# Reordered tail of the last three batches, with new PSUM banks and waits for the expert up-projections

A Trainium2 kernel in raw Bass, reviewed for correctness before it was run.

## The reference

~~~python
import numpy as np
import jax
import jax.numpy as jnp
def _softmax(x, axis=-1):
    return jax.nn.softmax(x, axis=axis)
def _gelu(x):
    return jax.nn.gelu(x, approximate=True)
def _silu(x):
    return jax.nn.silu(x)
def _sigmoid(x):
    return jax.nn.sigmoid(x)
def _layernorm(x, axis=-1, eps=1e-05):
    m = jnp.mean(x, axis=axis, keepdims=True)
    v = jnp.var(x, axis=axis, keepdims=True)
    return (x - m) / jnp.sqrt(v + eps)
def _scatter_add(tgt, idx, src, axis=0):
    return tgt.at[idx].add(src)
def _segment_sum(src, seg, n):
    return jax.ops.segment_sum(src, seg, n)
kernel_name = 'mk_seq_postln_d1_jaxref_r4_98ecc4'
def setup_inputs(seed: int=0):
    np.random.seed(seed)
    _w = jnp.asarray
    def _L0_attn_setup():
        import jax, jax.numpy as jnp
        import numpy as np
        B, T, H = (4, 512, 512)
        def _wkv(time_decay, time_first, k, v):
            td = -jnp.exp(time_decay.astype(jnp.float32))
            tf = time_first.astype(jnp.float32)
            kT = jnp.swapaxes(k, 0, 1).astype(jnp.float32)
            vT = jnp.swapaxes(v, 0, 1).astype(jnp.float32)
            bd = (k.shape[0], k.shape[2])
            init = (jnp.zeros(bd, jnp.float32), jnp.zeros(bd, jnp.float32), jnp.full(bd, -1e+38, jnp.float32))
            def step(carry, kv_t):
                num, den, mx = carry
                kt, vt = kv_t
                mfo = jnp.maximum(mx, kt + tf)
                e1 = jnp.exp(mx - mfo)
                e2 = jnp.exp(kt + tf - mfo)
                out = (e1 * num + e2 * vt) / (e1 * den + e2)
                mfs = jnp.maximum(mx + td, kt)
                e1s = jnp.exp(mx + td - mfs)
                e2s = jnp.exp(kt - mfs)
                return ((e1s * num + e2s * vt, e1s * den + e2s, mfs), out)
            _, outT = jax.lax.scan(step, init, (kT, vT))
            return jnp.swapaxes(outT, 0, 1).astype(k.dtype)
        key = jax.random.key(seed)
        ks = jax.random.split(key, 10)
        s = 0.02
        return {'hidden': jax.random.normal(ks[0], (B, T, H), jnp.float32), 'time_decay': jax.random.normal(ks[1], (H,), jnp.float32), 'time_first': jax.random.normal(ks[2], (H,), jnp.float32), 'time_mix_key': jax.random.uniform(ks[3], (1, 1, H), jnp.float32), 'time_mix_value': jax.random.uniform(ks[4], (1, 1, H), jnp.float32), 'time_mix_receptance': jax.random.uniform(ks[5], (1, 1, H), jnp.float32), 'Wk': jax.random.normal(ks[6], (H, H), jnp.float32) * s, 'Wv': jax.random.normal(ks[7], (H, H), jnp.float32) * s, 'Wr': jax.random.normal(ks[8], (H, H), jnp.float32) * s, 'Wo': jax.random.normal(ks[9], (H, H), jnp.float32) * s}
    _L0_attn_in = _L0_attn_setup()
    def _L0_ffn_setup():
        import jax, jax.numpy as jnp
        import numpy as np
        H = 512
        E = 8
        K = 2
        I = 16
        key = jax.random.key(seed)
        k1, k2, k3, k4 = jax.random.split(key, 4)
        B, T = (2, 1024)
        x = jax.random.normal(k1, (B, T, H), dtype=jnp.float32)
        router_w = jax.random.normal(k2, (E, H), dtype=jnp.float32) / np.sqrt(H)
        down_w = jax.random.normal(k3, (E, I, H), dtype=jnp.float32) / np.sqrt(H)
        up_w = jax.random.normal(k4, (E, H, I), dtype=jnp.float32) / np.sqrt(I)
        return {'x': x, 'router_w': router_w, 'down_w': down_w, 'up_w': up_w}
    _L0_ffn_in = _L0_ffn_setup()
    _d = {'L0_attn_hidden': _L0_attn_in['hidden'], 'L0_attn_time_decay': _L0_attn_in['time_decay'], 'L0_attn_time_first': _L0_attn_in['time_first'], 'L0_attn_time_mix_key': _L0_attn_in['time_mix_key'], 'L0_attn_time_mix_value': _L0_attn_in['time_mix_value'], 'L0_attn_time_mix_receptance': _L0_attn_in['time_mix_receptance'], 'L0_attn_Wk': _L0_attn_in['Wk'], 'L0_attn_Wv': _L0_attn_in['Wv'], 'L0_attn_Wr': _L0_attn_in['Wr'], 'L0_attn_Wo': _L0_attn_in['Wo'], 'L0_ffn_router_w': _L0_ffn_in['router_w'], 'L0_ffn_down_w': _L0_ffn_in['down_w'], 'L0_ffn_up_w': _L0_ffn_in['up_w']}
    _x0 = _d['L0_attn_hidden']
    _d['L0_attn_hidden'] = jax.random.normal(jax.random.fold_in(jax.random.key(seed), 1), (8, 512, 512), dtype=_x0.dtype)
    del _x0
    return _d
def reference(L0_attn_hidden, L0_attn_time_decay, L0_attn_time_first, L0_attn_time_mix_key, L0_attn_time_mix_value, L0_attn_time_mix_receptance, L0_attn_Wk, L0_attn_Wv, L0_attn_Wr, L0_attn_Wo, L0_ffn_router_w, L0_ffn_down_w, L0_ffn_up_w):
    def _L0_attn_ref(hidden, time_decay, time_first, time_mix_key, time_mix_value, time_mix_receptance, Wk, Wv, Wr, Wo):
        import jax, jax.numpy as jnp
        import numpy as np
        B, T, H = (4, 512, 512)
        def _wkv(time_decay, time_first, k, v):
            td = -jnp.exp(time_decay.astype(jnp.float32))
            tf = time_first.astype(jnp.float32)
            kT = jnp.swapaxes(k, 0, 1).astype(jnp.float32)
            vT = jnp.swapaxes(v, 0, 1).astype(jnp.float32)
            bd = (k.shape[0], k.shape[2])
            init = (jnp.zeros(bd, jnp.float32), jnp.zeros(bd, jnp.float32), jnp.full(bd, -1e+38, jnp.float32))
            def step(carry, kv_t):
                num, den, mx = carry
                kt, vt = kv_t
                mfo = jnp.maximum(mx, kt + tf)
                e1 = jnp.exp(mx - mfo)
                e2 = jnp.exp(kt + tf - mfo)
                out = (e1 * num + e2 * vt) / (e1 * den + e2)
                mfs = jnp.maximum(mx + td, kt)
                e1s = jnp.exp(mx + td - mfs)
                e2s = jnp.exp(kt - mfs)
                return ((e1s * num + e2s * vt, e1s * den + e2s, mfs), out)
            _, outT = jax.lax.scan(step, init, (kT, vT))
            return jnp.swapaxes(outT, 0, 1).astype(k.dtype)
        shifted = jnp.pad(hidden, ((0, 0), (1, 0), (0, 0)))[:, :-1]
        key = hidden * time_mix_key + shifted * (1.0 - time_mix_key)
        value = hidden * time_mix_value + shifted * (1.0 - time_mix_value)
        rec = hidden * time_mix_receptance + shifted * (1.0 - time_mix_receptance)
        k = key @ Wk
        v = value @ Wv
        r = jax.nn.sigmoid(rec @ Wr)
        rwkv = _wkv(time_decay, time_first, k, v)
        return r * rwkv @ Wo
    def _L0_ffn_ref(x, router_w, down_w, up_w):
        import jax, jax.numpy as jnp
        import numpy as np
        H = 512
        E = 8
        K = 2
        I = 16
        logits = jnp.einsum('bth,eh->bte', x, router_w)
        weights = jax.nn.softmax(logits, axis=-1)
        top_w, top_idx = jax.lax.top_k(weights, K)
        topk_mask = jnp.sum(jax.nn.one_hot(top_idx, E, dtype=x.dtype), axis=-2)
        gate = weights * topk_mask
        h = jnp.einsum('bth,eih->beti', x, down_w)
        a = jax.nn.silu(h)
        expert_out = jnp.einsum('beti,ehi->beth', a, up_w)
        out = jnp.einsum('beth,bte->bth', expert_out, gate)
        return out
    x = L0_attn_hidden
    x = _layernorm(x + _L0_attn_ref(x, L0_attn_time_decay, L0_attn_time_first, L0_attn_time_mix_key, L0_attn_time_mix_value, L0_attn_time_mix_receptance, L0_attn_Wk, L0_attn_Wv, L0_attn_Wr, L0_attn_Wo), axis=-1)
    x = _layernorm(x + _L0_ffn_ref(x, L0_ffn_router_w, L0_ffn_down_w, L0_ffn_up_w), axis=-1)
    return x
_drawn_inputs = setup_inputs
def setup_inputs(seed=0):
    import zlib
    import numpy as np
    out = dict(_drawn_inputs(seed))
    spreads = {}
    factors = {'L0_attn_time_mix_key': 4.851,
     'L0_attn_time_mix_receptance': 5.471,
     'L0_attn_Wk': 3.529,
     'L0_attn_Wr': 3.493,
     'L0_attn_time_first': 3.13}
    for name, (base, spread) in spreads.items():
        noise = np.random.default_rng([zlib.crc32(name.encode()), seed]).standard_normal(out[name].shape)
        drawn = base * np.exp(spread * noise) if base else spread * noise
        out[name] = jnp.asarray(drawn.astype(out[name].dtype))
    for name, factor in factors.items():
        out[name] = (out[name] * factor).astype(out[name].dtype)
    return out
~~~

## The kernel before

This version passed the check below.

Parts that the change does not touch are left out, as marked.

~~~python
import math
from contextlib import ExitStack
import concourse.bass as bass
from concourse import mybir
F32 = mybir.dt.float32
F32R = mybir.dt.float32r
ALU = mybir.AluOpType
ACT = mybir.ActivationFunctionType
AX = mybir.AxisListType
NB, T, H = 8, 512, 512
C = H // 128
NT = T // 128
E, I = 8, 16
EI = E * I
HD = EI + E
U = NB * C
LAST = NB - 1
NEG = -1e38
EPS = 1e-5
NKT = 4
NRW = 8
CLIP = 22.0
E_CLIP = math.exp(-CLIP)
TABLES = "natural_log_exp_and_others"
def rwkv_moe_postln(nc, x, xt, vec, wk, wv, wr, wo, dr, up, tri, out):
    with ExitStack() as ctx:
        def sb(name, shape, dt=F32):
            return ctx.enter_context(nc.sbuf_tensor(name, shape, dt))
        def bank(name):
            return ctx.enter_context(nc.psum_tensor(name, [128, 512], F32))
        def sem(name):
            return ctx.enter_context(nc.semaphore(name))
        WKH, WKL = sb("WKH", [128, C, H], F32R), sb("WKL", [128, C, H], F32R)
        WVH, WVL = sb("WVH", [128, C, H], F32R), sb("WVL", [128, C, H], F32R)
        WRH, WRL = sb("WRH", [128, C, H], F32R), sb("WRL", [128, C, H], F32R)
        WO = sb("WO", [128, C, H])
        DR = sb("DR", [128, C, HD])
        UP = sb("UP", [128, H])
        IDN = sb("IDN", [128, 128])
        TRI = sb("TRI", [128, E * E])
        VEC = sb("VEC", [128, 5, C])
        CST = sb("CST", [128, 4, C])
        XT = sb("XT", [128, C, T + 1])
        XN = [sb(f"XN{i}", [128, NT, H]) for i in range(2)]
        D = sb("D", [128, C, T])
        KT = [sb(f"KT{i}", [128, T]) for i in range(NKT)]
        KH, KL = sb("KH", [128, C, T], F32R), sb("KL", [128, C, T], F32R)
        VH, VL = sb("VH", [128, C, T], F32R), sb("VL", [128, C, T], F32R)
        RH, RL = sb("RH", [128, C, T], F32R), sb("RL", [128, C, T], F32R)
        M = sb("M", [128, T + 1])
        EX = [sb(f"EX{i}", [128, 2, T]) for i in range(2)]
        NUM, DEN = sb("NUM", [128, T + 1]), sb("DEN", [128, T + 1])
        NU, DQ = sb("NU", [128, T]), sb("DQ", [128, T])
        SCR = sb("SCR", [128, C, T])
        RW = [sb(f"RW{i}", [128, T]) for i in range(NRW)]
        X1T = sb("X1T", [128, C, T])
        HS = [sb(f"HS{i}", [128, NT, HD]) for i in range(2)]
        AGT = sb("AGT", [128, T])
        GS = sb("GS", [128, 3, NT * E])
        GM = sb("GM", [128, 3, NT])
        SUM1, SQ1, LV1, RS1, NM1 = (sb(n + "1", [128, 3 * NT]) for n in ("SUM", "SQ", "LV", "RS", "NM"))
        ST, MV = sb("ST", [128, 7, 6]), sb("MV", [128, 7, 2])
        SUM2, SQ2, LV2, RS2, NM2 = (sb(n + "2", [128, 3 * NT]) for n in ("SUM", "SQ", "LV", "RS", "NM"))
        PK = [bank("PK0"), bank("PK1")]
        PV, PR = bank("PV"), bank("PR")
        PP, PH, PT, PU = bank("PP"), bank("PH"), bank("PT"), bank("PU")
        TD, NTD, CC, QB = (CST[:, i, :] for i in range(4))
        JUNK = SCR[:, 3, :]
# ... lines 69 to 82 left out
        STEPS = [(b, 0, NT) for b in range(LAST)] + [(LAST, 0, NT // 2), (LAST, NT // 2, NT)]
# ... lines 84 to 87 left out
        class Part:
            def __init__(self, k):
                self.b, lo, hi = STEPS[k]
                self.tiles, self.n = range(NT * self.b + lo, NT * self.b + hi), hi - lo
                tail = self.b == LAST
                x = SCR if tail else X1T
                hs = spare[:, 0:NT * HD].rearrange("p (n h) -> p n h", n=NT) if tail else HS[self.b % 2]
                gs = spare[:, 640:736].rearrange("p (i e) -> p i e", i=3) if tail else GS
                gm = spare[:, 768:780].rearrange("p (i n) -> p i n", i=3) if tail else GM
                self.s1, self.s2 = (x[:, i, EI * lo:EI * hi] for i in range(2))
                self.gt, self.eq = (x[:, 2 if tail else 1, o + E * E * lo:o + E * E * hi] for o in (0, 256))
                self.hs = hs[:, lo:hi, :]
                self.gs = [gs[:, i, E * lo:E * hi] for i in range(3)]
                self.gm = [gm[:, i, lo:hi] for i in range(3)]
                self.agt = (DQ if tail else AGT)[:, 128 * lo:128 * hi]
                self.turned_at = ((PK[0], PH)[lo // 2] if tail else PU)[:, 0:128 * (hi - lo)]
            def tiled(self, a):
                return a.rearrange("p (n h) -> p n h", n=self.n)
        PARTS = [Part(k) for k in range(len(STEPS))]
        def tail_bank(t, *banks):
            return banks[t % NT][:, :]
        def projected_at(t):
            return tail_bank(t, PP, PT, PK[0], PH) if t // NT == LAST else PP[:, :]
        def turned_at(t):
            return tail_bank(t, PK[1], PV, PK[1], PV) if t // NT == LAST else PT[:, :]
        def x1t_at(t):
            b, n = divmod(t, NT)
            if b == LAST:
                return D[:, :, 128 * n:128 * n + 128]
            return X1T[:, 2 + t % 2, :].rearrange("p (c t) -> p c t", c=C)
        def hidden_at(t):
            return ((PR, PP)[t % 2] if t // NT == LAST else PH)[:, 0:HD]
        def up_at(t):
            if t // NT == LAST:
                return tail_bank(t, PT, PU, PK[1], PV)
            return tail_bank(t, PU, PR, PP, PU) if t // NT == LAST - 1 else PU[:, :]
        MEASURED = [NT * (LAST - 2) + 3, NT * (LAST - 1) + 1, NT * (LAST - 1) + 3, NT * LAST + 1, NT * LAST + 3]
        MEASURED1 = [NT * LAST + 1, NT * LAST + 3]
        def squared(t, measured):
            return t + 1 - sum(m <= t for m in measured)
        def hs_at(t):
            p = PARTS[step_of(t)]
            return p.hs[:, t - p.tiles[0], :]
        def sems(names):
            return {n: sem("s_" + n) for n in names.split()}
        q = sems("vec ws00 ws01 ws02 ws10 ws11 ws12 ws20 ws21 ws22 wo dr up tri out0 out1 out2 out3 xt0 xt1 xt2 xt3 xn0 xn1 xn2 xn3 xm0 xm1 xm2 xm3 "
                 "cm idn etd td cc hw lwk lw z0 d0 "
                 "d kt hi lo k v r kc vc rc m w rl eb ea eq den p num bb c e rr t g ln f rw "
                 "wo_ res st1 mv1 sq1 lv1 rs1 nm1 nrp tr x1t h hc gx gm gd gr gs gw gt ge gq ga gk gg "
                 "sa se sl sg sh agd agt agc up_ res2 st2 mv2 sq2 lv2 rs2 nm2 nrm2")
        block = ctx.enter_context(nc.Block())
        SLOTS = range(U)
        def tiles_of(s):
            if s < C:
                return []
            if s < C * LAST:
                return [s - C]
            return list(range(NT * (LAST - 1), NT * LAST))[2 * (s - C * LAST):2 * (s - C * LAST) + 2]
        def batch(b):
            return 0 <= b < NB
        def gated(s):
            if s == U - 1:
                return LAST - 1
            return s // C - 2 if s % C == 1 and batch(s // C - 2) else None
        @block.sync
        def _(eng):
            def load_xt(b, c):
                if b:
                    eng.wait_ge(q["kt"], 3 * C * (b - 1) + 2 * C + c + 1)
                eng.dma_start(XT[:, c, 1:T + 1], xt[b, 128 * c:128 * c + 128, :]).then_inc(q[f"xt{c}"], 16)
            def load_xn(b, n):
                if b == LAST:
                    eng.wait_ge(q["kt"], 3 * C * NB)
                    eng.dma_start(XT[:, n, 1:T + 1], x[b, 128 * n:128 * n + 128, :]).then_inc(q[f"xt{n}"], 16)
                    return
# ... lines 163 to 192 left out
            for b in range(1, LAST):
# ... lines 194 to 197 left out
                for c in range(C):
                    if b + 2 <= LAST:
                        load_xt(b + 2, c)
                    elif b == LAST - 1:
                        load_xn(LAST, c)
                for n in range(2, NT if b >= 2 else 0):
                    store(b - 2, n)
                for n in range(2, NT if b >= 2 else 0):
                    load_xn(b, n)
            for b in range(LAST - 2, NB):
                for n in range(NT):
                    store(b, n)
            for n in range(NT):
                eng.wait_ge(q[f"out{n}"], 16 * NB)
        @block.tensor
        def _(eng):
# ... lines 214 to 240 left out
            def key(u):
                if u >= 2:
                    eng.wait_ge(q["num"], u - 1)
                last = split(PK[u % 2], (WKH, WKL), KH, KL, u, 0, "kc") if u >= C else whole(PK[u % 2], X1T, u, 0)
                last.then_inc(q["k"], 1)
            def value(u):
# ... lines 247 to 249 left out
            def rec(u):
                eng.wait_ge(q["rw"], u)
                last = split(PR, (WRH, WRL), RH, RL, u, 2, "rc") if u >= C else whole(PR, XN[1], u, 2)
                last.then_inc(q["r"], 1)
            def projected(t, chunks):
# ... lines 255 to 259 left out
            def project(t):
# ... lines 261 to 265 left out
                else:
                    eng.wait_ge(q["res"], t)
                projected(t, range(C)).then_inc(q["wo_"], 1)
            def project_most(t):
                n = t % NT
                eng.wait_ge(q["rw"], U - 1)
                if n == 0:
                    eng.wait_ge(q["res"], NT * LAST)
                elif n == 1:
                    eng.wait_ge(q["x1t"], NT * LAST)
                elif n == 2:
                    eng.wait_ge(q["num"], U - 1)
                else:
                    eng.wait_ge(q["hc"], NT * LAST)
                projected(t, range(C - 1))
            def project_rest(t):
                eng.wait_ge(q["rw"], U)
                projected(t, range(C - 1, C)).then_inc(q["wo_"], 1)
            def turn(t):
                b, n = divmod(t, NT)
                if t == 0:
                    eng.wait_ge(q["idn"], 1)
                elif b < LAST:
                    eng.wait_ge(q["x1t"], t)
                elif n == 0:
                    eng.wait_ge(q["num"], U)
                elif n == 1:
                    eng.wait_ge(q["c"], U)
                else:
# ... lines 295 to 299 left out
                last.then_inc(q["tr"], 1)
            def hidden(t):
                b, n = divmod(t, NT)
                if t == 0:
                    eng.wait_ge(q["dr"], 16)
                if b == LAST and n == 0:
                    eng.wait_ge(q["rw"], U)
                elif b == LAST and n == 1:
                    eng.wait_ge(q["res"], NT * LAST + 1)
                elif b == LAST:
                    eng.wait_ge(q["hc"], t - 1)
                elif t:
                    eng.wait_ge(q["hc"], t)
                eng.wait_ge(q["x1t"], t + 1)
                for c in range(C):
                    last = eng.matmul(hidden_at(t), x1t_at(t)[:, c, :], DR[:, c, :],
                                      start=(c == 0), stop=(c == C - 1))
                last.then_inc(q["h"], 1)
            def ffn_turn(k):
                p = PARTS[k]
                eng.wait_ge(q["agd"], k + 1)
                if p.b == LAST:
                    eng.wait_ge(q["res"], NT * LAST + 3 + k - LAST)
                else:
                    eng.wait_ge(q["res2"], NT * k)
                for n in range(p.n):
                    o = slice(128 * n, 128 * n + 128)
                    last = eng.transpose(p.turned_at[:, o], p.s2[:, o], IDN[:, :])
                last.then_inc(q["agt"], 1)
            def ffn_up(t):
                b, n = divmod(t, NT)
                k = step_of(t)
                o = 128 * (t - PARTS[k].tiles[0])
                if t == 0:
                    eng.wait_ge(q["up"], 16)
                eng.wait_ge(q["agc"], k + 1)
                if b == LAST and n == 0:
                    eng.wait_ge(q["res"], t + 2)
                elif b == LAST and n >= 2:
                    eng.wait_ge(q["x1t"], t + 1)
                elif b == LAST - 1 and 0 < n < NT - 1:
                    eng.wait_ge(q["hc"], NT * LAST + 2 + n)
                elif b == LAST - 1 and n:
                    eng.wait_ge(q["res2"], t - 2)
                else:
                    eng.wait_ge(q["res2"], t)
                eng.matmul(up_at(t), PARTS[k].agt[:, o:o + 128], UP[:, :],
                           start=True, stop=True).then_inc(q["up_"], 1)
            eng.wait_ge(q["z0"], 1)
            for _ in range(5):
                eng.matmul(PP[:, :], RW[0][:, 0:128], RW[0][:, :], start=True, stop=True)
            key(0)
            key(1)
            value(0)
            for s in SLOTS:
                b, j = divmod(s, C)
                t2, t3 = NT * (b - 2), NT * (b - 3)
                now, past = tiles_of(s), tiles_of(s - 1)
                if 0 < s < U - 1:
                    key(s + 1)
                if j == 3 and s < U - 1 and batch(b - 2):
                    ffn_up(t2 + 1)
                if j == 0 and batch(b - 3):
                    ffn_up(t3 + 3)
                if j == 0:
                    for t in now[:1]:
                        project(t)
                rec(s)
                if j == 2 and batch(b - 2):
                    ffn_turn(b - 2)
                for t in past[:1]:
                    turn(t)
                for t in now[:1] if j else []:
                    project(t)
                if j == 3 and s < U - 1 and batch(b - 2):
                    ffn_up(t2 + 2)
                for t in past[1:]:
                    turn(t)
                if j == 0:
                    value(s + 1)
                for t in past[:1]:
                    hidden(t)
                if j and s < U - 1:
                    value(s + 1)
                for t in past[1:] if s < U - 2 else []:
                    hidden(t)
                for t in now[1:]:
                    project(t)
                if j == 2 and s < U - 2 and batch(b - 2):
                    ffn_up(t2)
            t5, t6, t7 = (NT * (LAST - i) for i in (2, 1, 0))
            project_most(t7)
            hidden(t6 + 3)
            project_most(t7 + 1)
            ffn_up(t5)
            project_most(t7 + 2)
            project_most(t7 + 3)
            for n in range(NT):
                project_rest(t7 + n)
            ffn_up(t5 + 1)
            for n in range(2):
                turn(t7 + n)
            hidden(t7)
            turn(t7 + 2)
            hidden(t7 + 1)
            turn(t7 + 3)
            ffn_up(t5 + 2)
            hidden(t7 + 2)
            hidden(t7 + 3)
            ffn_up(t5 + 3)
            ffn_turn(LAST - 1)
            ffn_turn(LAST)
            for t in range(t6, t7):
                ffn_up(t)
            ffn_turn(LAST + 1)
            for t in range(t7, NT * NB):
                ffn_up(t)
        @block.scalar
        def _(eng):
            eng.preload_act_table_set(TABLES)
            def act(s, *a, **k):
                eng.activation(*a, **k).then_inc(q[s], 1)
            def decay_gates(u):
                j, w, ex = u % C, PK[u % 2], EX[u % 2]
                eng.wait_ge(q["w"], u + 1)
                if u >= 2:
                    eng.wait_ge(q["num"], u - 1)
                    eng.wait_ge(q["bb"], u - 1)
                    eng.wait_ge(q["e"], u - 1)
                if u == 0:
                    eng.wait_ge(q["cc"], 2)
                act("rl", ex[:, 0, :], w[:, :], ACT.Relu, scale=-1.0)
                act("rl", ex[:, 1, :], w[:, :], ACT.Relu, bias=QB[:, j:j + 1], scale=-1.0)
                act("rl", w[:, :], w[:, :], ACT.Relu)
            def decay_exps(u):
                w, ex = PK[u % 2], EX[u % 2]
                eng.wait_ge(q["rl"], 3 * u + 1)
                act("eb", ex[:, 0, :], ex[:, 0, :], ACT.Exp, scale=-1.0)
                eng.wait_ge(q["rl"], 3 * u + 3)
                act("ea", w[:, :], w[:, :], ACT.Exp, scale=-1.0)
                act("eq", ex[:, 1, :], ex[:, 1, :], ACT.Exp, bias=CLIP, scale=-1.0)
            def receptance(u):
                eng.wait_ge(q["r"], u + 1)
                act("rr", PR[:, :], PR[:, :], ACT.Relu, bias=CLIP)
                eng.wait_ge(q["rr"], u + 1)
                act("t", PR[:, :], PR[:, :], ACT.Exp, scale=-1.0)
            def log_g(u):
                eng.wait_ge(q["g"], u + 1)
                act("ln", PR[:, :], PR[:, :], ACT.Ln, scale=math.exp(CLIP))
            def factor(u):
                eng.wait_ge(q["ln"], u + 1)
                act("f", PR[:, :], PR[:, :], ACT.Exp, scale=-1.0)
            def highs(b, which, chunks=range(C)):
                high, done, freed = ((KH, "k", "kc"), (VH, "v", "vc"), (RH, "r", "rc"))[which]
                for c in chunks:
                    eng.wait_ge(q["kt"], C * (3 * b + which) + c + 1)
                    if b > 1 and c < C - 1:
                        eng.wait_ge(q[freed], (C - 1) * (b - 2) + c + 1)
                    elif b > 1:
                        eng.wait_ge(q[done], C * b)
                    act("hi", high[:, c, :], full(b, which, c), ACT.Copy)
            def spread(t):
                if t in MEASURED1:
                    i = MEASURED1.index(t)
                    eng.wait_ge(q["mv1"], i + 1)
                    act("lv1", LV1[:, col(t)], MV[:, 5 + i, 1:2], ACT.Ln, bias=EPS)
                else:
                    eng.wait_ge(q["res"], t + 1)
                    act("sq1", JUNK, xn_at(t), ACT.Square, bias=SUM1[:, col(t)], scale=-float(H),
                        accum_out=SQ1[:, col(t)])
# ... lines 470 to 472 left out
                act("rs1", RS1[:, col(t)], LV1[:, col(t)], ACT.Exp, scale=-0.5)
            def spread2(t):
                if t in MEASURED:
                    i = MEASURED.index(t)
# ... lines 477 to 485 left out
                act("rs2", RS2[:, col(t)], LV2[:, col(t)], ACT.Exp, scale=-0.5)
            def turned(t):
                eng.wait_ge(q["tr"], t + 1)
                if t == NT * LAST:
                    eng.wait_ge(q["lo"], 3 * C * LAST)
                elif 2 <= t < NT * LAST:
                    eng.wait_ge(q["h"], t - 1)
                act("x1t", x1t_at(t), turned_at(t).rearrange("p (c t) -> p c t", c=C), ACT.Copy)
            def hidden_copy(t):
                eng.wait_ge(q["h"], t + 1)
                act("hc", hs_at(t), hidden_at(t), ACT.Copy)
            def ffn_in(k):
                p = PARTS[k]
                eng.wait_ge(q["hc"], p.tiles[-1] + 1)
# ... lines 500 to 508 left out
                act("sg", p.s1, p.s1, ACT.Exp, scale=-1.0)
            def ffn_out(k):
                p = PARTS[k]
                eng.wait_ge(q["agt"], k + 1)
# ... lines 513 to 524 left out
            for s in SLOTS:
# ... lines 526 to 529 left out
                for t in past[1:]:
                    spread(t)
                if j == 0 and batch(b - 3):
                    spread2(t3 + 2)
                if j == 3 and s < U - 1 and batch(b - 2):
                    spread2(t2)
                if j == 2 and batch(b + 1):
                    highs(b + 1, 0)
                if j == 3 and batch(b + 1):
                    highs(b + 1, 1)
                if k is not None and s < U - 1:
                    ffn_in(k)
                if j == 2 and batch(b - 2):
                    ffn_out(b - 2)
                receptance(s)
                if s == U - 1:
                    hidden_copy(NT * LAST - 1)
                for t in past[:1]:
                    turned(t)
                if j == 3 and b and batch(b + 1):
                    highs(b + 1, 2, range(2))
                if s < U - 1:
                    decay_gates(s + 1)
                log_g(s)
                factor(s)
                if j == 3 and b and batch(b + 1):
                    highs(b + 1, 2, range(2, C))
                for t in past[1:]:
                    turned(t)
                if s < U - 1:
                    decay_exps(s + 1)
                if s < 2:
                    high_weights(s + 1)
                for t in past[:1]:
                    hidden_copy(t)
                if j == 0 and batch(b - 3):
                    spread2(t3 + 3)
                if j == 3 and s < U - 1 and batch(b - 2):
                    spread2(t2 + 1)
                for t in now[:1]:
                    spread(t)
                if s == 3:
                    highs(1, 2)
                for t in past[1:] if s < U - 2 else []:
                    hidden_copy(t)
            t5, t6, t7 = (NT * (LAST - i) for i in (2, 1, 0))
            ffn_in(LAST - 1)
            spread2(t5)
            for n in range(NT):
                spread(t7 + n)
            for n in range(2):
                turned(t7 + n)
            hidden_copy(t7)
            turned(t7 + 2)
            hidden_copy(t7 + 1)
            turned(t7 + 3)
            ffn_in(LAST)
            hidden_copy(t7 + 2)
            hidden_copy(t7 + 3)
            spread2(t5 + 1)
            ffn_in(LAST + 1)
            ffn_out(LAST - 1)
            spread2(t5 + 2)
            ffn_out(LAST)
            spread2(t5 + 3)
            spread2(t6)
            spread2(t6 + 1)
            ffn_out(LAST + 1)
            spread2(t6 + 2)
            spread2(t6 + 3)
            for n in range(NT):
                spread2(t7 + n)
        @block.vector
        def _(eng):
            def scan_max(u):
                j = u % C
                eng.wait_ge(q["k"], u + 1)
                eng.wait_ge(q["w"], u)
                eng.tensor_tensor_scan(M[:, 1:T + 1], TD[:, j:j + 1].to_broadcast([128, T]), PK[u % 2][:, :], NEG,
                                       ALU.add, ALU.max).then_inc(q["m"], 1)
            def lead(u):
                j, pk = u % C, PK[u % 2]
                eng.wait_ge(q["m"], u + 1)
                eng.scalar_tensor_tensor(out=pk[:, :], in0=pk[:, :], scalar=NTD[:, j:j + 1],
                                         in1=M[:, 0:T], op0=ALU.add, op1=ALU.subtract).then_inc(q["w"], 1)
            def scan_den(u):
                eng.wait_ge(q["eb"], u + 1)
                eng.wait_ge(q["ea"], u + 1)
                eng.wait_ge(q["e"], u)
                eng.tensor_tensor_scan(DEN[:, 1:T + 1], PK[u % 2][:, :], EX[u % 2][:, 0, :], 0.0, ALU.mult, ALU.add)\
                   .then_inc(q["den"], 1)
            def value_kept(u):
                b = EX[u % 2][:, 0, :]
                eng.wait_ge(q["v"], u + 1)
                eng.wait_ge(q["den"], u + 1)
                eng.tensor_tensor(b, b, PV[:, :], ALU.mult).then_inc(q["p"], 1)
            def value_now(u):
                eng.wait_ge(q["eq"], u + 1)
                eng.wait_ge(q["p"], u + 1)
                eng.tensor_tensor(PV[:, :], EX[u % 2][:, 1, :], PV[:, :], ALU.mult).then_inc(q["bb"], 1)
            def scan_num(u):
                eng.wait_ge(q["p"], u + 1)
                eng.wait_ge(q["c"], u)
                eng.tensor_tensor_scan(NUM[:, 1:T + 1], PK[u % 2][:, :], EX[u % 2][:, 0, :], 0.0, ALU.mult, ALU.add)\
                   .then_inc(q["num"], 1)
            def numerator(u):
# ... lines 636 to 639 left out
            def gate(u):
                eng.wait_ge(q["e"], u + 1)
                eng.wait_ge(q["t"], u + 1)
                eng.scalar_tensor_tensor(out=PR[:, :], in0=PR[:, :], scalar=E_CLIP, in1=DQ[:, :],
                                         op0=ALU.add, op1=ALU.mult).then_inc(q["g"], 1)
            def weigh(u):
                eng.wait_ge(q["f"], u + 1)
                eng.wait_ge(q["c"], u + 1)
                if u >= NRW:
                    eng.wait_ge(q["wo_"], NT * ((u - NRW) // C + 1))
                eng.tensor_tensor(RW[u % NRW][:, :], NU[:, :], PR[:, :], ALU.mult).then_inc(q["rw"], 1)
            def mix(b, which, c):
                if b:
# ... lines 653 to 661 left out
            def mixes(b, which, *chunks):
                if batch(b):
                    for c in chunks:
                        mix(b, which, c)
            def residual(t):
                b, n = divmod(t, NT)
                if b == LAST:
                    eng.wait_ge(q[f"xt{n}"], 16 * (NB + 1))
                else:
                    eng.wait_ge(q[f"x{'nm'[b % 2]}{n}"], 16 * (b // 2 + 1))
                eng.wait_ge(q["wo_"], t + 1)
                eng.scalar_tensor_tensor(out=xn_at(t), in0=projected_at(t), scalar=1.0, in1=xn_at(t), op0=ALU.mult,
                                         op1=ALU.add, accum_out=SUM1[:, col(t)]).then_inc(q["res"], 1)
            def residual2(t):
                eng.wait_ge(q["up_"], t + 1)
                eng.scalar_tensor_tensor(out=xn_at(t), in0=up_at(t), scalar=1.0, in1=xn_at(t), op0=ALU.mult,
                                         op1=ALU.add, accum_out=SUM2[:, col(t)]).then_inc(q["res2"], 1)
            def moments(t):
                i = MEASURED1.index(t)
                eng.wait_ge(q["res"], t + 1)
                eng.bn_stats(ST[:, 5 + i, :], xn_at(t)).then_inc(q["st1"], 1)
                eng.wait_ge(q["st1"], i + 1)
# ... lines 684 to 767 left out
            for s in SLOTS:
# ... lines 769 to 777 left out
                for t in past[1:]:
                    residual(t)
                if j == 0 and batch(b - 3):
                    residual2(t3 + 3)
                if s < U - 1:
                    scan_max(s + 1)
# ... lines 784 to 790 left out
                if j == 3:
                    if s < U - 1 and batch(b - 2):
                        residual2(t2 + 1)
                    if b:
                        mixes(b + 1, 2, 0, 1)
                gate(s)
                if j == 1:
                    mixes(b + 1, 0, 3)
                if j == 2:
                    mixes(b + 1, 1, *((2,) if b else (0, 1)))
                if j == 3:
                    mixes(b + 1, 2, *((2,) if b else (0, 1, 2)))
                if s == U - 1:
                    gate_scores(LAST - 1)
                if s == 0:
                    low_weights()
                weigh(s)
                for t in now[:1]:
                    residual(t)
                if j == 0 and b:
                    mixes(b + 1, 0, 0, 1, 2)
                if j == 2:
                    mixes(b + 1, 1, *((3,) if b else (2, 3)))
                    if s < U - 2 and batch(b - 2):
                        residual2(t2)
                if j == 3:
                    mixes(b + 1, 2, 3)
                    if s < U - 1 and batch(b - 2):
                        residual2(t2 + 2)
                if k is not None and s < U - 1:
                    silu(k)
                if s < U - 2 and gated(s + 1) is not None:
                    gate_scores(gated(s + 1))
            t5, t6, t7 = (NT * (LAST - i) for i in (2, 1, 0))
            residual2(t5)
            gate_top(LAST - 1)
            silu(LAST - 1)
            residual(t7)
            residual(t7 + 1)
            moments(t7 + 1)
            residual(t7 + 2)
            residual(t7 + 3)
            moments(t7 + 3)
            residual2(t5 + 1)
            gate_scores(LAST)
            gate_top(LAST)
            residual2(t5 + 2)
            gate_scores(LAST + 1)
            silu(LAST)
            gate_top(LAST + 1)
            residual2(t5 + 3)
            residual2(t6)
            silu(LAST + 1)
            moments2(t5 + 3)
            residual2(t6 + 1)
            moments2(t6 + 1)
            residual2(t6 + 2)
            residual2(t6 + 3)
            moments2(t6 + 3)
            residual2(t7)
            residual2(t7 + 1)
            moments2(t7 + 1)
            residual2(t7 + 2)
            residual2(t7 + 3)
            moments2(t7 + 3)
        @block.gpsimd
        def _(eng):
            def difference(b, c):
                if b == 0 and c == 0:
                    eng.wait_ge(q["cm"], 1)
                eng.wait_ge(q[f"xt{c}"], 16 * (b + 1))
                if b >= 2:
                    eng.wait_ge(q["lo"], 3 * C * (b - 2) + 2 * C + c + 1)
                eng.tensor_tensor(D[:, c, :], XT[:, c, 1:T + 1], XT[:, c, 0:T], ALU.subtract).then_inc(q["d"], 1)
            def lows(b, which, chunks=range(C)):
                hi, lo = ((KH, KL), (VH, VL), (RH, RL))[which]
                for c in chunks:
                    eng.wait_ge(q["hi"], C * (3 * (b - 1) + which) + c + 1)
                    eng.tensor_tensor(lo[:, c, :], full(b, which, c), hi[:, c, :].bitcast(F32), ALU.subtract)\
                       .then_inc(q["lo"], 1)
            def denominator(u):
                eng.wait_ge(q["den"], u + 1)
                eng.wait_ge(q["eq"], u + 1)
                eng.wait_ge(q["g"], u)
                eng.tensor_tensor(DQ[:, :], DEN[:, 0:T], EX[u % 2][:, 1, :], ALU.add).then_inc(q["e"], 1)
            def normalise(t):
                i = MEASURED1.index(t) if t in MEASURED1 else None
                total, scale = (SUM1[:, col(t)], -1.0 / H) if i is None else (MV[:, 5 + i, 0:1], -1.0)
                eng.wait_ge(q["rs1"], t + 1)
# ... lines 880 to 882 left out
                eng.tensor_scalar(xn_at(t), xn_at(t), RS1[:, col(t)], NM1[:, col(t)], ALU.mult, ALU.add)\
                   .then_inc(q["nrp"], 1)
            def normalise2(t):
                i = MEASURED.index(t) if t in MEASURED else None
                total, scale = (SUM2[:, col(t)], -1.0 / H) if i is None else (MV[:, i, 0:1], -1.0)
# ... lines 888 to 901 left out
                stage, high, low = ((X1T, WKH, WKL), (XN[0], WVH, WVL), (XN[1], WRH, WRL))[i]
                eng.wait_ge(q["hw"], i + 1)
                eng.tensor_tensor(low[:, :, :], stage[:, :, :], high[:, :, :].bitcast(F32), ALU.subtract)\
                   .then_inc(q["lw"], 1)
            for s in SLOTS:
                b, j = divmod(s, C)
                t2, t3 = NT * (b - 2), NT * (b - 3)
                now, past = tiles_of(s), tiles_of(s - 1)
                denominator(s)
                for t in past[1:]:
                    normalise(t)
                if j == 0 and batch(b + 1):
                    for c in range(C):
                        difference(b + 1, c)
                if s == 1:
                    low_weights(1)
                if j == 0 and batch(b - 3):
                    normalise2(t3 + 2)
                    normalise2(t3 + 3)
                if j == 2 and batch(b + 1):
                    lows(b + 1, 0)
                if s == 2:
                    low_weights(2)
                if j == 3 and batch(b + 1):
                    lows(b + 1, 1)
                if j == 3 and batch(b - 2):
                    if s < U - 1:
                        normalise2(t2)
                        normalise2(t2 + 1)
                if j == 3 and batch(b + 1):
                    lows(b + 1, 2)
                for t in now[:1]:
                    normalise(t)
            t5, t6, t7 = (NT * (LAST - i) for i in (2, 1, 0))
            normalise2(t5)
            for n in range(NT):
                normalise(t7 + n)
            for t in range(t5 + 1, NT * NB):
                normalise2(t)
def kernel(L0_attn_hidden, L0_attn_time_decay, L0_attn_time_first, L0_attn_time_mix_key,
           L0_attn_time_mix_value, L0_attn_time_mix_receptance, L0_attn_Wk, L0_attn_Wv, L0_attn_Wr,
           L0_attn_Wo, L0_ffn_router_w, L0_ffn_down_w, L0_ffn_up_w):
    import numpy as np
    import concourse.bacc as bacc
    from concourse.bass_utils import run_bass_kernel_spmd
    x = np.ascontiguousarray(L0_attn_hidden)
    rows = [np.asarray(a).reshape(C, 128) for a in
            (L0_attn_time_decay, L0_attn_time_first, L0_attn_time_mix_key, L0_attn_time_mix_value,
             L0_attn_time_mix_receptance)]
    down = np.asarray(L0_ffn_down_w).reshape(EI, H)
    arrays = {
        "x": x,
        "xt": np.ascontiguousarray(x.transpose(0, 2, 1)),
        "vec": np.ascontiguousarray(np.stack(rows).transpose(2, 0, 1)),
        "wk": np.ascontiguousarray(L0_attn_Wk),
        "wv": np.ascontiguousarray(L0_attn_Wv),
        "wr": np.ascontiguousarray(L0_attn_Wr),
        "wo": np.ascontiguousarray(L0_attn_Wo),
        "dr": np.ascontiguousarray(np.concatenate([down, np.asarray(L0_ffn_router_w)]).T),
        "up": np.ascontiguousarray(np.asarray(L0_ffn_up_w).transpose(0, 2, 1).reshape(EI, H)),
        "tri": np.broadcast_to(np.tril(np.ones((E, E), np.float32), -1).reshape(1, E * E), (128, E * E)).copy(),
    }
    nc = bacc.Bacc("TRN2", target_bir_lowering=False, num_devices=1)
    args = [nc.dram_tensor("in_" + n, a.shape, mybir.dt.from_np(a.dtype), kind="ExternalInput").ap()
            for n, a in arrays.items()]
    out = nc.dram_tensor("out_0", (NB, T, H), F32, kind="ExternalOutput").ap()
    rwkv_moe_postln(nc, *args, out)
    r = run_bass_kernel_spmd(nc, [{"in_" + n: a for n, a in arrays.items()}], core_ids=[0])
    return r.results[0]["out_0"]
~~~

## The change

The change shortens the tail after the last recurrence slot. The final batch's output projections, its first three transposes and its first router matmuls now go ahead of the leftover up-projections of batch `LAST - 2`, and the rest are interleaved with them. Those up-projections are spread over `PU`, `PT` and `PK[0]` instead of sharing `PU`, so several can be in flight before the Vector engine consumes them. The waits in `ffn_up` are extended for the new banks, and the Scalar, Vector and GPSIMD tails are reordered to match.

~~~diff
--- before.py
+++ after.py
@@ -119,9 +119,11 @@
             return ((PR, PP)[t % 2] if t // NT == LAST else PH)[:, 0:HD]
         def up_at(t):
             if t // NT == LAST:
                 return tail_bank(t, PT, PU, PK[1], PV)
-            return tail_bank(t, PU, PR, PP, PU) if t // NT == LAST - 1 else PU[:, :]
+            if t // NT == LAST - 1:
+                return tail_bank(t, PU, PR, PP, PU)
+            return tail_bank(t, PU, PT, PK[0], PU) if t // NT == LAST - 2 else PU[:, :]
         MEASURED = [NT * (LAST - 2) + 3, NT * (LAST - 1) + 1, NT * (LAST - 1) + 3, NT * LAST + 1, NT * LAST + 3]
         MEASURED1 = [NT * LAST + 1, NT * LAST + 3]
         def squared(t, measured):
             return t + 1 - sum(m <= t for m in measured)
@@ -338,9 +340,11 @@
                 elif b == LAST and n >= 2:
                     eng.wait_ge(q["x1t"], t + 1)
                 elif b == LAST - 1 and 0 < n < NT - 1:
                     eng.wait_ge(q["hc"], NT * LAST + 2 + n)
-                elif b == LAST - 1 and n:
+                elif b == LAST - 2 and 0 < n < NT - 1:
+                    eng.wait_ge(q["res"], NT * LAST + 1 + n)
+                elif b >= LAST - 2 and n:
                     eng.wait_ge(q["res2"], t - 2)
                 else:
                     eng.wait_ge(q["res2"], t)
                 eng.matmul(up_at(t), PARTS[k].agt[:, o:o + 128], UP[:, :],
@@ -390,22 +394,24 @@
             t5, t6, t7 = (NT * (LAST - i) for i in (2, 1, 0))
             project_most(t7)
             hidden(t6 + 3)
             project_most(t7 + 1)
-            ffn_up(t5)
+            project_rest(t7)
+            project_rest(t7 + 1)
             project_most(t7 + 2)
+            project_rest(t7 + 2)
+            turn(t7)
             project_most(t7 + 3)
-            for n in range(NT):
-                project_rest(t7 + n)
-            ffn_up(t5 + 1)
-            for n in range(2):
-                turn(t7 + n)
+            project_rest(t7 + 3)
+            turn(t7 + 1)
             hidden(t7)
             turn(t7 + 2)
+            ffn_up(t5)
             hidden(t7 + 1)
+            ffn_up(t5 + 1)
             turn(t7 + 3)
+            hidden(t7 + 2)
             ffn_up(t5 + 2)
-            hidden(t7 + 2)
             hidden(t7 + 3)
             ffn_up(t5 + 3)
             ffn_turn(LAST - 1)
             ffn_turn(LAST)
@@ -573,33 +579,31 @@
                 for t in past[1:] if s < U - 2 else []:
                     hidden_copy(t)
             t5, t6, t7 = (NT * (LAST - i) for i in (2, 1, 0))
             ffn_in(LAST - 1)
-            spread2(t5)
-            for n in range(NT):
-                spread(t7 + n)
-            for n in range(2):
-                turned(t7 + n)
+            spread(t7)
+            spread(t7 + 1)
+            turned(t7)
+            spread(t7 + 2)
+            turned(t7 + 1)
             hidden_copy(t7)
+            spread(t7 + 3)
             turned(t7 + 2)
             hidden_copy(t7 + 1)
             turned(t7 + 3)
+            hidden_copy(t7 + 2)
             ffn_in(LAST)
-            hidden_copy(t7 + 2)
             hidden_copy(t7 + 3)
+            ffn_in(LAST + 1)
+            spread2(t5)
             spread2(t5 + 1)
-            ffn_in(LAST + 1)
             ffn_out(LAST - 1)
+            ffn_out(LAST)
             spread2(t5 + 2)
-            ffn_out(LAST)
             spread2(t5 + 3)
-            spread2(t6)
-            spread2(t6 + 1)
             ffn_out(LAST + 1)
-            spread2(t6 + 2)
-            spread2(t6 + 3)
-            for n in range(NT):
-                spread2(t7 + n)
+            for t in range(t6, NT * NB):
+                spread2(t)
         @block.vector
         def _(eng):
             def scan_max(u):
                 j = u % C
@@ -821,28 +825,28 @@
                     silu(k)
                 if s < U - 2 and gated(s + 1) is not None:
                     gate_scores(gated(s + 1))
             t5, t6, t7 = (NT * (LAST - i) for i in (2, 1, 0))
-            residual2(t5)
             gate_top(LAST - 1)
+            residual(t7)
             silu(LAST - 1)
-            residual(t7)
             residual(t7 + 1)
             moments(t7 + 1)
             residual(t7 + 2)
             residual(t7 + 3)
             moments(t7 + 3)
-            residual2(t5 + 1)
+            residual2(t5)
             gate_scores(LAST)
             gate_top(LAST)
+            residual2(t5 + 1)
             residual2(t5 + 2)
             gate_scores(LAST + 1)
             silu(LAST)
+            residual2(t5 + 3)
             gate_top(LAST + 1)
-            residual2(t5 + 3)
-            residual2(t6)
             silu(LAST + 1)
             moments2(t5 + 3)
+            residual2(t6)
             residual2(t6 + 1)
             moments2(t6 + 1)
             residual2(t6 + 2)
             residual2(t6 + 3)
@@ -932,12 +936,11 @@
                     lows(b + 1, 2)
                 for t in now[:1]:
                     normalise(t)
             t5, t6, t7 = (NT * (LAST - i) for i in (2, 1, 0))
-            normalise2(t5)
             for n in range(NT):
                 normalise(t7 + n)
-            for t in range(t5 + 1, NT * NB):
+            for t in range(t5, NT * NB):
                 normalise2(t)
 def kernel(L0_attn_hidden, L0_attn_time_decay, L0_attn_time_first, L0_attn_time_mix_key,
            L0_attn_time_mix_value, L0_attn_time_mix_receptance, L0_attn_Wk, L0_attn_Wv, L0_attn_Wr,
            L0_attn_Wo, L0_ffn_router_w, L0_ffn_down_w, L0_ffn_up_w):
~~~

## The check

The check is the build for the chip, then a run in the instruction-level simulator with its race detector on. The run must end, and the outputs must be finite and agree with the reference within bounds. The ways it can end:

A. it passes
B. a data race: two accesses to the same memory (SBUF, PSUM or DRAM) that nothing orders, a PSUM bank conflict among them
C. a semaphore race: a wait that different increments can meet, or an increment or clear that is not ordered with a wait and can change what the wait sees
D. deadlock or hang: instructions wait on each other for ever, whether the build finds the cycle, the simulator stops, or the run times out
E. NaN or inf turns up in an output or on the way
F. wrong values: finite, but they differ from the reference by more than the check allows
G. a read of memory that was never written or still holds another tile's data, or an access out of bounds
H. the build refuses the kernel: no space, an operand or instruction that the hardware rules do not allow, or a check of the builder such as low-precision accumulation
I. the chip stops the program with an error

## The review, before the run

Numbers used: `LAST` = 7, `t5` = 20, `t6` = 24, `t7` = 28. `residual2(t)` raises `res2` to t+1, in tile order.

**New banks for batch 5.**
- `up_at` gives tile 20 `PU`, 21 `PT`, 22 `PK[0]` and 23 `PU`.
- Tile 20 waits `res2 >= 20` and `agc >= 6`. That covers `residual2(19)` and the copy of `ffn_turn(5)` out of `PU`. Safe.
- Tile 21 waits `res >= 30`, so `residual(29)` has read `PT`. Safe.
- Tile 22 waits `res >= 31`, so `residual(30)` has read `PK[0]`. Safe.
- Tile 23 waits `res2 >= 21`, so tile 20 has left `PU`. Safe.

**Later users of those banks.**
- `ffn_turn(6)` waits `res2 >= 24`, which frees `PU`, `PT` and `PK[0]` together.
- `ffn_turn(7)` into `PK[0]` and `ffn_up(28)` into `PT` follow it on the tensor queue. Safe.
- `AGT` is rewritten by `ffn_out(6)` only after `ffn_turn(6)`, which follows `ffn_up(23)`. Safe.

**Moved projections, turns and hiddens.** Each keeps its own wait.
- `turn(28)` needs `num >= 32` for `PK[1]`, and `turn(29)` needs `c >= 32` for `PV`.
- `hidden(28)` needs `rw >= 32` for `PR`, and `hidden(29)` needs `res >= 29` for `PP`.
- `hidden(30)` and `hidden(31)` need `hc >= 29` and `hc >= 30`. All are safe.

**Deadlock.**
- `residual(28)` to `residual(31)` need the `project_rest` calls, which no longer stand behind an up-projection.
- `residual2(20)` needs `ffn_up(20)`, behind `turn(30)`. The `spread` and `turned` calls that `turn(30)` depends on precede it in Scalar order.
- `gate_scores(8)` needs `hidden_copy(31)`. `hidden(31)` follows `ffn_up(22)`, which needs only `res >= 31` and `agc`.
- `ffn_turn(6)` needs `residual2(23)`, which needs `ffn_up(23)`, already issued. No cycle found.
- `normalise2(20)` moves behind `normalise(31)`, but the `nrm2` order is unchanged.

**The least trusted place: the widened branch in `ffn_up`.** `elif b == LAST - 1 and n:` became `elif b >= LAST - 2 and n:`, with `eng.wait_ge(q["res2"], t - 2)`.
- For batches 5 and 6 only n = 3 reaches it. The previous user of `PU` is tile t-3, so t-2 is the right count.
- `b >= LAST - 2` also admits batch 7. There n = 0 and n >= 2 are taken by earlier branches, but n = 1 is not.
- Before the change, tile 29 fell to the `else` and waited `res2 >= 29`. It now waits `res2 >= 27`.

`up_at(29)` is the second of `PT, PU, PK[1], PV`, so `PU`. `up_at(27)` is the fourth of `PU, PR, PP, PU`, also `PU`. Overwriting it needs `residual2(27)` finished, so `res2 >= 28`. At 27 only `residual2(26)` is known to be done.

**Other possible orderings for that pair.** None helps.
- `ffn_up(27)` waits `res2 >= 25`.
- `ffn_turn(8)` waits `agd >= 9` and `res >= 32`. The Vector work behind both stands before `residual2(24)`.
- `ffn_up(28)` waits `res >= 30` and `agc >= 8`.
- `ffn_up(29)` itself needs `agc >= 8`, from `ffn_out(7)`, which precedes `spread2(24)`.

**Timing.** The tensor engine can be parked at tile 29 when `residual2(26)` completes. That increment releases the matmul into `PU` just as the Vector engine starts `residual2(27)`, which reads all of `PU`. The read and the write cover the same 128×512 floats. The Trainium skill's page "PSUM — Partial Sum Buffer" says such a pair on one bank and quadrant is a collision that the hardware does not arbitrate. Wrong values could follow for tile 27, but the race detector should object first.

Shapes, dtypes and numerics are untouched. The reordering introduces no unwritten read.

Chances: A 4%, B 90%, C 1%, D 2%, E 0.5%, F 1.5%, G 0.5%, H 0.3%, I 0.2%.

Forecast: B

## The result

The version failed with a data race.

~~~text
PsumBankConflict: PSUM bank conflict (core 0): DVE READ(PU) and the earlier PE WRITE(PU) both use PSUM bank 7, partitions 0-31, and nothing orders them: the earlier instruction is PE instruction #1507 and engine DVE is only synchronized with PE instructions through #1503. Two engines may not access one 2048-byte PSUM bank within the same 32-partition quadrant at the same time, reads included and whether or not their bytes overlap (here partitions 0-127 on PE and 0-127 on DVE): the bank is one single-ported RAM per partition and the hardware does not arbitrate. On trn2 the NEFF runs to completion and NRT reports TRAINIUM_NC_ERROR_TYPE_PSUM_COLLISION (NRT_EXEC_COMPLETED_WITH_ERR, code 1004), a colliding read can return corrupted data and a colliding Activation or DVE write is mostly dropped; measured for every pairing of a PE write, an Activation read or write and a DVE read or write in one block, clean across quadrants and across banks. Order the two with a semaphore wait, or put them on different banks. (neuron-cc's scheduler fences such pairs, in a pass concourse does not run; Tile serializes the accesses to each PSUM bank.)
Prior Instruction I-2309 :  PE Matmult wait:S[s_res2]>=27 out=[dt.float32@PU_set:[[512, 128], [1, 512]]] in=[dt.float32@UP_set:[[512, 128], [1, 512]], dt.float32@DQ_set+128:[[512, 128], [1, 128]]] start_tensor_calc=True stop_tensor_calc=True tile_size=(128, 128) tile_position=(0, 0)  update:S[s_up_]++1
Current Instruction I-5461 : DVE TensorScalarPtr wait:S[s_up_]>=28 out=[dt.float32@XN0_set+1536:[[2048, 128], [1, 512]], dt.float32@SUM2_set+3:[[12, 128], [1, 1]]] in=[dt.float32@PU_set:[[512, 128], [1, 512]], 1, dt.float32@XN0_set+1536:[[2048, 128], [1, 512]]] op0=AluOpType.mult reverse0=False op1=AluOpType.add reverse1=False apply_transpose=False is_tensor_scalar_addr=False is_scalar_tensor_tensor=True is_tensor_tensor_scan=False negate_second_output=False  update:S[s_res2]++1
~~~

## The repair

A later version passed the same check. Against the failing version:

~~~diff
--- before.py
+++ after.py
@@ -337,20 +337,22 @@
                 eng.wait_ge(q["agc"], k + 1)
                 if b == LAST and n == 0:
                     eng.wait_ge(q["res"], t + 2)
                 elif b == LAST and n >= 2:
                     eng.wait_ge(q["x1t"], t + 1)
                 elif b == LAST - 1 and 0 < n < NT - 1:
                     eng.wait_ge(q["hc"], NT * LAST + 2 + n)
                 elif b == LAST - 2 and 0 < n < NT - 1:
                     eng.wait_ge(q["res"], NT * LAST + 1 + n)
-                elif b >= LAST - 2 and n:
+                elif LAST - 2 <= b < LAST and n:
                     eng.wait_ge(q["res2"], t - 2)
+                elif b == LAST:
+                    eng.wait_ge(q["res2"], NT * LAST)
                 else:
                     eng.wait_ge(q["res2"], t)
                 eng.matmul(up_at(t), PARTS[k].agt[:, o:o + 128], UP[:, :],
                            start=True, stop=True).then_inc(q["up_"], 1)
             eng.wait_ge(q["z0"], 1)
             for _ in range(5):
                 eng.matmul(PP[:, :], RW[0][:, 0:128], RW[0][:, :], start=True, stop=True)
             key(0)
             key(1)
~~~

## Why

The fault is one branch in `ffn_up`, widened to serve batch 5:

`elif b >= LAST - 2 and n:`
`eng.wait_ge(q["res2"], t - 2)`

`LAST` is 7, so the condition admits batches 5, 6 and 7. For batches 5 and 6 only n = 3 gets this far. Their tiles with n = 1 and 2 leave through the branches with `0 < n < NT - 1`, and n = 0 fails the `and n` test.

In batch 7, n = 0 and n >= 2 leave through the two `b == LAST` branches above. Tile n = 1, which is tile 29, had no branch of its own. In the old code it fell to the `else` and waited `res2 >= 29`. After the change it waits `res2 >= 27`.

The count `t - 2` covers the bank's last user only when that user is tile t-3 or earlier. That holds for `tail_bank(t, PU, PT, PK[0], PU)` and `tail_bank(t, PU, PR, PP, PU)`, where n = 3 follows n = 0 in `PU`. It does not hold for `tail_bank(t, PT, PU, PK[1], PV)`. Tile 29 takes `PU`, and the last up-projection in `PU` before it is tile 27. `residual2(27)` must have finished, which means `res2 >= 28`. The value 27 shows only that `residual2(26)` is done.

The report names this pair.
- **The write:** the PE instruction waits `S[s_res2]>=27`, writes `PU` and reads `DQ_set+128`. `Part` 7 keeps its activations in `DQ[:, 0:256]`, and tile 29 starts at 128 × (29 − 28) = 128. Tile 31 would start at 384.
- **The read:** the DVE instruction waits `S[s_up_]>=28`, reads `PU`, and adds into `XN0_set+1536`. For `residual2(27)` the wait is t + 1 = 28, and 1536 is 3 × 512, the fourth tile of its batch.

By its own wait, the read is ordered after the PE's work up to tile 27's matmul, and not after later PE work. The message puts the write at PE #1507 and the known progress at #1503. In the code, the two transposes of `ffn_turn(LAST + 1)`, `ffn_up(28)` and `ffn_up(29)` follow `ffn_up(27)`. That makes four, if waits carry no number of their own. The report does not spell out that numbering, so the identification rests on the operands.

Two branch changes in the repair remove the fault:
- `elif LAST - 2 <= b < LAST and n:` takes batch 7 out of the `t - 2` rule.
- `elif b == LAST:` with `eng.wait_ge(q["res2"], NT * LAST)` catches the only remaining batch 7 tile, n = 1, and waits for 28.

This is a cure. `res2` is raised by the instruction that reads `PU`, and 28 is the count that includes `residual2(27)`. It is one less than the old 29, which also waited for tile 28, a tile that lives in `PT`. The first line alone would send tile 29 back to the `else` and 29, which should also order the pair (not run).

The new banks in `up_at`, the branch with `NT * LAST + 1 + n`, and the reordered tails on the four compute engines are not at fault. The repair leaves them alone and the repaired version passed. The evidence does not say what values the failing version would have given, because the run stopped at the conflict.

## On a chip

Yes, it can harm a chip: the Trainium skill's page "PSUM — Partial Sum Buffer" says a PE write meeting a VectorE read on one bank and quadrant is not arbitrated, ends with status 1004, and mostly gives the reader wrong data. By the code, if the matmul of tile 29 lands before `residual2(27)` starts, there need be no collision, but tile 27 then adds tile 29's product. Whether either happens in a given run depends on timing, and no chip run is shown.

## The review in hindsight

The review named the fault, the pair of tiles and the letter. The step that decided it was following the widened condition into the batch it was not needed for: "`b >= LAST - 2` also admits batch 7. There n = 0 and n >= 2 are taken by earlier branches, but n = 1 is not."

It then looked up the bank of tile 29 and its previous user in `up_at`, got `PU` and tile 27, and compared the needed 28 with the given 27. The report shows the same wait value, the same bank and the same reader.

It also did not stop at the weak wait. It went through the waits of `ffn_up(27)`, `ffn_turn(8)`, `ffn_up(28)` and `agc` to see whether another of them ordered the pair, and found none. That closed the chance that the weaker count was harmless. The outcome shows no real flaw in the argument.

## What to carry to other kernels

When a condition in an if/elif chain is widened, list every index that now reaches it, including those that used to fall through to the last branch, and compute the old and the new wait for each. A wait count that is right for a reused PSUM bank under one bank rotation may be too low under another: find the bank's previous user and check that the count includes that user's read. A completion count that is one too low can leave a PE write and a VectorE read unordered, which the skill's PSUM page describes as a collision the hardware does not arbitrate.
